# A change to a kernel

A Trainium2 kernel in Tile for eight cores. Each change is traced through the code before it is run; then its result is given, and at the end why.

## The inputs

From the reference program:

~~~python
kernel_name = 'mk_seq_preln_d1_jaxref_r8_56d71a'
_drawn_inputs = setup_float32
def setup_float32(seed: int=0):
    np.random.seed(seed)
    _w = jnp.asarray
    def _L0_attn_setup():
        import math
        import jax, jax.numpy as jnp
        import numpy as np
        B, T, H = (2, 256, 128)
        NH, WINDOW = (16, 32)
        HD = H // NH
        key = jax.random.key(0)
        ks = jax.random.split(key, 4)
        x = jax.random.normal(ks[0], (B, T, H), dtype=jnp.float32)
        W_qkv = jax.random.normal(ks[1], (H, 3 * H), dtype=jnp.float32) * (1.0 / math.sqrt(H))
        b_qkv = jnp.zeros((3 * H,), dtype=jnp.float32)
        W_out = jax.random.normal(ks[2], (H, H), dtype=jnp.float32) * (1.0 / math.sqrt(H))
        b_out = jnp.zeros((H,), dtype=jnp.float32)
        return {'x': x, 'W_qkv': W_qkv, 'b_qkv': b_qkv, 'W_out': W_out, 'b_out': b_out}
    _L0_attn_in = _L0_attn_setup()
    def _L0_ffn_setup():
        import jax, jax.numpy as jnp
        import numpy as np
        DIM = 128
        HID = 512
        E = 8
        TOPK = 2
        ALPHA = 2.0
        B, T = (1, 256)
        DOWN_SCALE = 0.01
        key = jax.random.key(0)
        ks = jax.random.split(key, 8)
        s = 1.0 / np.sqrt(DIM)
        sh = 1.0 / np.sqrt(HID)
        return {'x': jax.random.normal(ks[0], (B, T, DIM), jnp.float32), 'w_router': jax.random.uniform(ks[1], (DIM, E), jnp.float32, -s, s), 'w_up': jax.random.uniform(ks[2], (E - 1, DIM, HID), jnp.float32, -s, s), 'w_gate': jax.random.uniform(ks[3], (E - 1, DIM, HID), jnp.float32, -s, s), 'w_down': jax.random.normal(ks[4], (E - 1, HID, DIM), jnp.float32) * DOWN_SCALE, 'ws_up': jax.random.uniform(ks[5], (DIM, HID), jnp.float32, -s, s), 'ws_gate': jax.random.uniform(ks[6], (DIM, HID), jnp.float32, -s, s), 'ws_down': jax.random.normal(ks[7], (HID, DIM), jnp.float32) * DOWN_SCALE}
    _L0_ffn_in = _L0_ffn_setup()
    _d = {'L0_attn_x': _L0_attn_in['x'], 'L0_attn_W_qkv': _L0_attn_in['W_qkv'], 'L0_attn_b_qkv': _L0_attn_in['b_qkv'], 'L0_attn_W_out': _L0_attn_in['W_out'], 'L0_attn_b_out': _L0_attn_in['b_out'], 'L0_ffn_w_router': _L0_ffn_in['w_router'], 'L0_ffn_w_up': _L0_ffn_in['w_up'], 'L0_ffn_w_gate': _L0_ffn_in['w_gate'], 'L0_ffn_w_down': _L0_ffn_in['w_down'], 'L0_ffn_ws_up': _L0_ffn_in['ws_up'], 'L0_ffn_ws_gate': _L0_ffn_in['ws_gate'], 'L0_ffn_ws_down': _L0_ffn_in['ws_down']}
    _x0 = _d['L0_attn_x']
    _d['L0_attn_x'] = jax.random.normal(jax.random.fold_in(jax.random.key(0), 1), (8, 512, 128), dtype=_x0.dtype)
    del _x0
    return _d
def setup_float32(seed=0):
    import zlib
    import numpy as np
    out = dict(_drawn_inputs(seed))
    spreads = {'L0_attn_b_qkv': (0.0, 0.1), 'L0_attn_b_out': (0.0, 0.1)}
    factors = {'L0_ffn_w_router': 3.015,
     'L0_ffn_w_up': 2.869,
     'L0_ffn_w_gate': 2.977,
     'L0_ffn_w_down': 2.875}
    for name, (base, spread) in spreads.items():
        noise = np.random.default_rng([zlib.crc32(name.encode()), seed]).standard_normal(out[name].shape)
        drawn = base * np.exp(spread * noise) if base else spread * noise
        out[name] = jnp.asarray(drawn.astype(out[name].dtype))
    for name, factor in factors.items():
        out[name] = (out[name] * factor).astype(out[name].dtype)
    return out
def setup_inputs():
    return {k: jnp.asarray(v).astype(jnp.bfloat16) for k, v in setup_float32(0).items()}
~~~

## The kernel

This version passes the check below.

~~~python
import numpy as np
import ml_dtypes
import concourse.bass as bass
import concourse.tile as tile
from concourse import mybir
F32 = mybir.dt.float32
F16 = mybir.dt.float16
BF16 = mybir.dt.bfloat16
I32 = mybir.dt.int32
ACT = mybir.ActivationFunctionType
OP = mybir.AluOpType
AX = mybir.AxisListType
NEG = -1e30
def input_shard_spec():
    return {"L0_attn_x": (("core_a", "core_b", "hbm"), None, None)}
def _consts():
    p = np.arange(128)
    c = p // 32
    qq = p % 32
    k = np.arange(64)
    ident = np.eye(128)
    mask = np.where((k[None] >= qq[:, None] + 1) & (k[None] <= qq[:, None] + 32), 0.0, NEG)
    mask0 = np.where((k[None] >= 32) & (mask == 0.0), 0.0, NEG)
    irep = (qq[:, None] == np.arange(32)[None]).astype(np.float64)
    hm = ((qq[:, None] // 8) == np.arange(4)[None]).astype(np.float64)
    aneg = np.where((p % 8 == 0)[:, None], -1.0, 0.0) * np.ones((1, 64))
    tri = (p[:, None] >= p[None, :]).astype(np.float64)
    ones = np.ones((128, 128))
    iota = np.ones((128, 1)) * np.arange(256)[None]
    c16a = np.concatenate([ident, hm, aneg], axis=1).astype(np.float16)
    c16 = np.concatenate([tri, ones, iota], axis=1).astype(np.float16)
    cbf = np.concatenate([ident, mask, mask0, irep], axis=1).astype(ml_dtypes.bfloat16)
    return c16a, c16, cbf
def kernel(tc: tile.TileContext, ins: dict, outs: list) -> None:
    nc = tc.nc
    x = ins["L0_attn_x"]
    out = outs[0]
    c16a_np, c16_np, cbf_np = _consts()
    c16a_d = nc.inline_tensor(c16a_np, name="c16a")
    c16_d = nc.inline_tensor(c16_np, name="c16")
    cbf_d = nc.inline_tensor(cbf_np, name="cbf")
    from contextlib import ExitStack
    with ExitStack() as es:
        sb = es.enter_context(tc.tile_pool(name="sb", bufs=1))
        wk = es.enter_context(tc.tile_pool(name="wk", bufs=2))
        ps = es.enter_context(tc.tile_pool(name="ps", bufs=1, space=bass.MemoryType.PSUM))
        es_u0 = ExitStack()
        ps_u0 = es_u0.enter_context(tc.tile_pool(name="ps_u0", bufs=1, space=bass.MemoryType.PSUM))
        es_pro = ExitStack()
        ps_pro = es_pro.enter_context(tc.tile_pool(name="ps_pro", bufs=1, space=bass.MemoryType.PSUM))
        es_ms = ExitStack()
        es_ms.enter_context(tc.manual_schedule())
        ones32 = sb.tile([128, 16], F32, name="ones32")
        nc.vector.memset(ones32[:], 1.0)
        dummy = sb.tile([1, 2], F32, name="dummy")
        nc.scalar.activation(out=dummy[:, 0:1], in_=ones32[0:1, 0:1], func=ACT.Exp)
        xn_t = sb.tile([128, 2, 2, 128], BF16, name="x_nat")
        xr = x[0, :, :].rearrange("(h p j) d -> p h j d", h=2, p=128)
        nc.sync.dma_start(out=xn_t[:, 0, :, :], in_=xr[:, 0, :, :])
        c16a = sb.tile([128, c16a_np.shape[1]], F16, name="c16as")
        nc.scalar.dma_start(out=c16a[:], in_=c16a_d[:, :])
        nc.sync.dma_start(out=xn_t[:, 1, :, :], in_=xr[:, 1, :, :])
        wqkv = sb.tile([128, 384], BF16, name="wqkv")
        nc.sync.dma_start(out=wqkv[:], in_=ins["L0_attn_W_qkv"][:, :])
        bcolb = sb.tile([128, 3], BF16, name="bcolb")
        nc.scalar.dma_start(out=bcolb[:], in_=ins["L0_attn_b_qkv"][:].rearrange("(c p) -> p c", p=128))
        cbf = sb.tile([128, cbf_np.shape[1]], BF16, name="cbfs")
        nc.scalar.dma_start(out=cbf[:], in_=cbf_d[:, :])
        wout = sb.tile([128, 128], BF16, name="wout")
        nc.sync.dma_start(out=wout[:], in_=ins["L0_attn_W_out"][:, :])
        bo = sb.tile([128, 128], BF16, name="bo")
        nc.sync.dma_start(out=bo[:], in_=ins["L0_attn_b_out"][:].unsqueeze(0).to_broadcast([128, 128]))
        wr = sb.tile([128, 8], BF16, name="wr")
        nc.sync.dma_start(out=wr[:], in_=ins["L0_ffn_w_router"][:, :])
        c16 = sb.tile([128, c16_np.shape[1]], F16, name="c16s")
        nc.sync.dma_start(out=c16[:], in_=c16_d[:, :])
        wu = sb.tile([128, 8, 512], BF16, name="wu")
        wg = sb.tile([128, 8, 512], BF16, name="wg")
        wd = sb.tile([128, 8, 4, 128], BF16, name="wd")
        nc.sync.dma_start(out=wu[:, 7, :], in_=ins["L0_ffn_ws_up"][:, :])
        nc.sync.dma_start(out=wg[:, 7, :], in_=ins["L0_ffn_ws_gate"][:, :])
        for e in range(7):
            nc.sync.dma_start(out=wu[:, e, :], in_=ins["L0_ffn_w_up"][e, :, :])
            nc.sync.dma_start(out=wg[:, e, :], in_=ins["L0_ffn_w_gate"][e, :, :])
        nc.sync.dma_start(out=wd[:, 7, :, :], in_=ins["L0_ffn_ws_down"][:, :].rearrange("(j p) d -> p j d", p=128))
        for e in range(7):
            nc.sync.dma_start(out=wd[:, e, :, :], in_=ins["L0_ffn_w_down"][e, :, :].rearrange("(j p) d -> p j d", p=128))
        id16 = c16a[:, 0:128]
        hm = c16a[:, 128:132]
        aneg = c16a[:, 132:196]
        idbf = cbf[:, 0:128]
        mask = cbf[:, 128:192]
        mask0 = cbf[:, 192:256]
        irep = cbf[:, 256:288]
        tri16 = c16[:, 0:128]
        ones16 = c16[:, 128:256]
        iota16 = c16[:, 256:512]
        SC = 1.0 / np.sqrt(8.0)
        PE = nc.tensor
        mhalf = sb.tile([128, 2], F32, name="mhalf")
        nc.gpsimd.memset(mhalf[:], -0.5)
        zero = sb.tile([128, 256], BF16, name="zero")
        nc.vector.memset(zero[:], 0.0)
        xnT = sb.tile([128, 544], F16, name="xnT")
        nc.vector.memset(xnT[:, 0:32], 0.0)
        qT = sb.tile([128, 512], F16, name="qT")
        kT = sb.tile([128, 544], F16, name="kT")
        nc.vector.memset(kT[:, 0:32], 0.0)
        Qz = sb.tile([128, 4, 512], F16, name="Qz")
        Kz = sb.tile([128, 4, 544], F16, name="Kz")
        nc.vector.memset(Kz[:, :, 0:32], 0.0)
        VW = sb.tile([128, 8, 2, 16, 9], F16, name="VW")
        nc.gpsimd.memset(VW[:], 0.0)
        m16s = []
        for n in range(4):
            mt_ = sb.tile([128, 288], F16, name=f"m16_{n}")
            nc.vector.memset(mt_[:], 0.0)
            m16s.append(mt_)
        x1 = sb.tile([128, 4, 128], F32, name="x1")
        rgs, xn2s, xn2Ts, xss = [], [], [], []
        for hf in range(2):
            xn2s.append(sb.tile([128, 2, 128], F16, name=f"xn2_{hf}"))
            xn2Ts.append(sb.tile([128, 256], F16, name=f"xn2T_{hf}"))
            xss.append(sb.tile([128, 512], BF16, name=f"xs_{hf}"))
            rg = sb.tile([1, 18], I32, name=f"rg_{hf}")
            nc.vector.memset(rg[:, 15:16], -1)
            nc.vector.memset(rg[:, 16:17], 1)
            nc.vector.memset(rg[:, 17:18], 2)
            rgs.append(rg)
        mines = [sb.tile([128, 2, 128], BF16, name=f"mine{k}") for k in range(2)]
        everys = [sb.tile([128, 8, 256], BF16, name=f"every{k}") for k in range(2)]
        hmx = sb.tile([128, 4, 256], F16, name="hmx")
        bcol = sb.tile([128, 3], F32, name="bcol")
        bqs = sb.tile([128, 1], F32, name="bqs")
        xb = sb.tile([128, 4, 128], F32, name="xb")
        iota8 = sb.tile([128, 8], F32, name="iota8")
        T = {}
        def ln_stats(src, hf, nm):
            st = wk.tile([128, 2, 6], F32, name="st" + nm, tag="st" + nm)
            mv = T["mv" + nm, hf] = wk.tile([128, 2, 2], F32, name="mv" + nm, tag="mv" + nm)
            for k in range(2):
                nc.vector.bn_stats(out=st[:, k, :], in_=src[:, k, :])
            for k in range(2):
                nc.vector.bn_aggr(out=mv[:, k, :], in_=st[:, k, :])
            ve = wk.tile([128, 2], F32, name="ve" + nm, tag="ve" + nm)
            nc.vector.tensor_scalar(out=ve[:], in0=mv[:, :, 1], scalar1=1e-5, scalar2=None, op0=OP.add)
            T["ve" + nm, hf] = ve
            if nm == "a":
                ln_pow(hf, nm)
        def ln_pow(hf, nm):
            ve = T["ve" + nm, hf]
            rs = T["rs" + nm, hf] = wk.tile([128, 2], F32, name="rs" + nm, tag="rs" + nm)
            nc.gpsimd.tensor_tensor(out=rs[:], in0=ve[:], in1=mhalf[:], op=OP.pow)
        def ln_norm(src, dst, hf, nm):
            mv, rs = T["mv" + nm, hf], T["rs" + nm, hf]
            for k in range(2):
                nc.vector.tensor_scalar(out=dst[:, k, :], in0=src[:, k, :], scalar1=mv[:, k, 0:1],
                                        scalar2=rs[:, k:k + 1], op0=OP.subtract, op1=OP.mult)
        def warm(ap, n):
            for _ in range(n):
                nc.tensor.matmul(ap, lhsT=zero[:, 0:128], rhs=zero[:], start=True, stop=True)
        def p_bias():
            nc.vector.tensor_copy(out=bcol[:], in_=bcolb[:])
            nc.vector.tensor_scalar(out=bqs[:], in0=bcol[:, 0:1], scalar1=SC, scalar2=None, op0=OP.mult)
        def p_hmx():
            for g in range(4):
                nc.scalar.activation(out=hmx[:, g, :], in_=zero[:], func=ACT.Identity, bias=hm[:, g:g + 1])
        def p_norm(hf):
            xn = T["xn", hf] = wk.tile([128, 2, 128], F16, name="xn", tag="xn")
            ln_norm(xn_t[:, hf, :, :], xn, hf, "a")
        def p_T(hf):
            tp = ps.tile([128, 2, 128], F16, name="tp", tag="psA")
            for j in range(2):
                nc.tensor.transpose(out=tp[:, j, :], in_=T["xn", hf][:, j, :], identity=id16)
            nc.scalar.activation(out=xnT[:, 32 + 256 * hf:288 + 256 * hf].rearrange("d (p j) -> d j p", j=2), in_=tp[:],
                                 func=ACT.Copy)
        def p_qk(hf):
            ks = slice(32 + 256 * hf, 288 + 256 * hf)
            pk = T["pk", hf] = ps_pro.tile([128, 256], F32, name="pk", tag=f"pk{hf}")
            pq = T["pq", hf] = ps_pro.tile([128, 256], F32, name="pq", tag=f"pq{hf}")
            nc.tensor.matmul(pk[:], lhsT=wqkv[:, 128:256], rhs=xnT[:, ks], start=True, stop=True)
            nc.tensor.matmul(pq[:], lhsT=wqkv[:, 0:128], rhs=xnT[:, ks], start=True, stop=True)
        def p_q(hf):
            o, pq = qT[:, 256 * hf:256 * hf + 256], T["pq", hf]
            if hf == 0:
                nc.vector.tensor_scalar(out=o, in0=pq[:], scalar1=bcol[:, 0:1], scalar2=SC, op0=OP.add, op1=OP.mult)
            else:
                nc.scalar.activation(out=o, in_=pq[:], func=ACT.Identity, bias=bqs[:], scale=SC)
        def p_k(hf):
            nc.scalar.activation(out=kT[:, 32 + 256 * hf:288 + 256 * hf], in_=T["pk", hf][:], func=ACT.Identity,
                                 bias=bcol[:, 1:2])
        def p_kz(hf, part=None):
            lo, n = (0, 256) if part is None else (128 * part, 128)
            ks = slice(32 + 256 * hf + lo, 32 + 256 * hf + lo + n)
            nc.vector.tensor_tensor(out=Kz[:, :, ks], in0=kT[:, ks].unsqueeze(1).to_broadcast([128, 4, n]),
                                    in1=hmx[:, :, 0:n], op=OP.mult)
        def p_qz(hf):
            cs = slice(256 * hf, 256 * hf + 256)
            nc.gpsimd.tensor_tensor(out=Qz[:, :, cs], in0=qT[:, cs].unsqueeze(1).to_broadcast([128, 4, 256]), in1=hmx[:],
                                    op=OP.mult)
        def p_v(hf):
            pv = ps.tile([128, 4, 16, 8], F32, name="pv", tag=("psB", "psA")[hf])
            for p4 in range(4):
                base = xnT[:, 64 * (4 * hf + p4):64 * (4 * hf + p4) + 96]
                for par in range(2):
                    nc.tensor.matmul(pv[64 * par:64 * par + 64, p4, :, :].rearrange("p a b -> p (a b)"),
                                     lhsT=base[:, 32 * par:32 * par + 64], rhs=wqkv[:, 256:384], start=True, stop=True)
            T["pv", hf] = pv
        def p_vwd(hf):
            pv = T["pv", hf]
            nc.vector.tensor_copy(out=VW[0:64, 4 * hf:4 * hf + 4, 0, :, 0:8], in_=pv[0:64])
        def p_vwa(hf):
            pv = T["pv", hf]
            nc.scalar.activation(out=VW[64:128, 4 * hf:4 * hf + 4, 1, :, 0:8], in_=pv[64:128], func=ACT.Copy)
        Ss, Mzs, PTs, Os = {}, {}, {}, {}
        UN = [(i, rp) for i in range(4) for rp in range(2)]
        def a_S(n, k=0):
            i, rp = UN[n]
            u = Ss[n] = (ps_att if n % 3 else ps_u0).tile([128, 2, 512], F32, name="U", tag="U")
            warm(u[:, 0, 0:256], k)
            for kind in range(2):
                for c in range(4):
                    b = 4 * i + c
                    mk = mask0 if b == 0 else mask
                    for rl in range(2):
                        rr = slice(64 * rp + 32 * rl, 64 * rp + 32 * rl + 32)
                        o = u[32 * c:32 * c + 32, rl, 0:256].rearrange("p (g k) -> p g k", g=4)
                        if kind == 0:
                            l, r = qT[rr, 32 * b:32 * b + 32], Kz[rr, :, 32 * b:32 * b + 64]
                        else:
                            l, r = irep[rr, :], mk[rr, :].unsqueeze(1).to_broadcast([32, 4, 64])
                        nc.tensor.matmul(o, lhsT=l, rhs=r, start=(kind == 0), stop=(kind == 1),
                                         tile_position=(rr.start, 32 * c))
        def a_R(n):
            nc.vector.tensor_reduce(out=m16s[n % 4][:, 0:288].rearrange("p (g x) -> p g x", x=72)[:, :, 0:64].rearrange(
                "p g (r y) -> p r g y", y=32)[:, :, :, 0], in_=Ss[n][:, :, 0:256].rearrange("p r (g k) -> p r g k", g=4),
                axis=AX.X, op=OP.max)
        def a_M(n):
            rp = UN[n][1]
            u = Ss[n]
            hp = slice(64 * rp, 64 * rp + 64)
            for g in range(4):
                nc.tensor.matmul(u[hp, g // 2, 128 * (g % 2):128 * (g % 2) + 128],
                                 lhsT=m16s[n % 4][:, 64 * g:64 * g + 64], rhs=id16, start=True, stop=True,
                                 tile_position=(0, 64 * rp))
        def a_Z(n):
            rp = UN[n][1]
            hp = slice(64 * rp, 64 * rp + 64)
            mz = Mzs[n] = wk.tile([128, 4, 128], F16, name="Mz", tag=f"Mz{rp}")
            nc.scalar.activation(out=mz[hp, :, :].rearrange("p (b g) q -> p b (g q)", b=2), in_=Ss[n][hp, :, 0:256], func=ACT.Copy)
        def a_T(n):
            i, rp = UN[n]
            u = Ss[n]
            for prl in range(2):
                for kind in range(3):
                    for par in range(2):
                        for rl in range(2):
                            c = 2 * prl + par
                            b = 4 * i + c
                            mk = mask0 if b == 0 else mask
                            rr = slice(64 * rp + 32 * rl, 64 * rp + 32 * rl + 32)
                            o = u[64 * par:64 * par + 64, rl, 256 + 128 * prl:384 + 128 * prl].rearrange("p (g q) -> p g q", g=4)
                            if kind == 0:
                                l, r = kT[rr, 32 * b:32 * b + 64], Qz[rr, :, 32 * b:32 * b + 32]
                            elif kind == 1:
                                l, r = mk[rr, :], irep[rr, :].unsqueeze(1).to_broadcast([32, 4, 32])
                            else:
                                l, r = aneg[rr, :], Mzs[n][rr, :, 32 * c:32 * c + 32]
                            nc.tensor.matmul(o, lhsT=l, rhs=r, start=(kind == 0), stop=(kind == 2),
                                             tile_position=(rr.start, 64 * par))
        def a_E(n):
            rp = UN[n][1]
            PTs[n] = wk.tile([128, 2, 2, 4, 32], F16, name="PT", tag="PT", bufs=4)
            nc.scalar.activation(out=PTs[n][:].rearrange("p r a g q -> p r (a g q)"), in_=Ss[n][:, :, 256:512], func=ACT.Exp)
        def a_V(n):
            i, rp = UN[n]
            hf, il = i // 2, i % 2
            if hf not in Os:
                Os[hf] = ps.tile([128, 2, 16, 9], F32, name="O", tag="psB")
            for hl in range(8):
                h = 8 * rp + hl
                for a in range(2):
                    p4 = 2 * il + a
                    nc.tensor.matmul(Os[hf][32 * p4:32 * p4 + 32, :, h, :], lhsT=PTs[n][:, hl // 4, a, hl % 4, :],
                                     rhs=VW[:, 4 * hf + p4, :, h, :], start=True, stop=True, tile_position=(0, 32 * p4))
        def t_norm(hf):
            O = Os[hf]
            rec = wk.tile([128, 2, 16], F32, name="rec", tag="rec")
            nc.vector.reciprocal(out=rec[:], in_=O[:, :, :, 8])
            On = T["On", hf] = wk.tile([128, 2, 16, 8], F16, name="On", tag="On")
            nc.vector.tensor_tensor(out=On[:].rearrange("p a h d -> p (a h) d"),
                                    in0=O[:, :, :, 0:8].rearrange("p a h d -> p (a h) d"),
                                    in1=rec[:].rearrange("p a h -> p (a h)").unsqueeze(2).to_broadcast([128, 32, 8]),
                                    op=OP.mult)
        def pst(hf, shape, dt, name):
            t = T[name, hf] = ps.tile(shape, dt, name=name, tag="ps" + "AB"[hf])
            return t
        def t_tT(hf):
            ot = pst(hf, [128, 2, 128], F16, "ot")
            for par in range(2):
                nc.tensor.transpose(out=ot[:, par, :], in_=T["On", hf][:, par, :, :].rearrange("p h d -> p (h d)"), identity=id16)
        def t_OT(hf):
            OT = T["OT", hf] = wk.tile([128, 256], F16, name="OT", tag="OT")
            nc.scalar.activation(out=OT[:].rearrange("f (a b q) -> f b a q", a=4, b=2),
                                 in_=T["ot", hf][:].rearrange("f b (a q) -> f b a q", a=4), func=ACT.Identity, bias=bcol[:, 2:3])
        def t_out(hf):
            op_ = pst(hf, [128, 2, 128], F32, "op")
            for j in range(2):
                nc.tensor.matmul(op_[:, j, :], lhsT=T["OT", hf][:].rearrange("f (p j) -> f j p", j=2)[:, j, :], rhs=wout[:],
                                 start=True, stop=True)
        def t_xh(hf):
            xh = T["xh", hf] = wk.tile([128, 2, 128], F16, name="xh", tag="xh")
            nc.vector.tensor_tensor(out=xh[:], in0=T["op", hf][:], in1=xb[:, 2 * hf:2 * hf + 2, :], op=OP.add)
        def t_x1(hf):
            nc.vector.tensor_tensor(out=x1[:, 2 * hf:2 * hf + 2, :], in0=T["op", hf][:], in1=xb[:, 2 * hf:2 * hf + 2, :], op=OP.add)
        def t_tph(hf):
            tph = pst(hf, [128, 2, 128], F16, "tph")
            for j in range(2):
                nc.tensor.transpose(out=tph[:, j, :], in_=T["xh", hf][:, j, :], identity=id16)
        def t_xT(hf):
            xT = T["xT", hf] = wk.tile([128, 256], F16, name="xT", tag="xT")
            nc.scalar.activation(out=xT[:], in_=T["tph", hf][:].rearrange("d j p -> d (j p)"), func=ACT.Copy)
        def r_w1():
            wm = T["wm", 0] = ps.tile([128, 8], F32, name="wm", tag="psA")
            nc.tensor.matmul(wm[:], lhsT=ones16, rhs=wr[:], start=True, stop=True)
        def r_w2():
            wrf = sb.tile([128, 8], F32, name="wrf")
            nc.vector.scalar_tensor_tensor(out=wrf[:], in0=T["wm", 0][:], scalar=-1.0 / 128, in1=wr[:], op0=OP.mult, op1=OP.add)
            nc.vector.tensor_copy(out=wrc[:, 0, :], in_=wrf[:])
            nc.vector.tensor_tensor(out=wrc[:, 1, :], in0=wrf[:], in1=wrc[:, 0, :], op=OP.subtract)
        def r_lg(hf):
            lg = pst(hf, [128, 2, 8], F32, "lg")
            for j in range(2):
                for k in range(2):
                    nc.tensor.matmul(lg[:, j, :], lhsT=T["xT", hf][:, 128 * j:128 * j + 128], rhs=wrc[:, k, :],
                                     start=(k == 0), stop=(k == 1))
        def r_top(hf):
            lg = T["lg", hf]
            mx = T["mx", hf] = wk.tile([128, 2, 8], F32, name="mx", tag="mx")
            ix = wk.tile([128, 2, 8], mybir.dt.uint32, name="ix", tag="ix")
            for j in range(2):
                nc.vector.max(out=mx[:, j, :], in_=lg[:, j, :])
            for j in range(2):
                nc.vector.max_index(out=ix[:, j, :], in_max=mx[:, j, :], in_values=lg[:, j, :])
            oh = T["oh", hf] = wk.tile([128, 8, 2], F16, name="oh", tag="oh")
            nc.vector.tensor_tensor(out=oh[:].rearrange("p e j -> p j e"), in0=iota8[:].unsqueeze(1).to_broadcast([128, 2, 8]),
                                    in1=ix[:, :, 0:1].to_broadcast([128, 2, 8]), op=OP.is_equal)
        def r_ls(hf):
            ls = T["ls", hf] = wk.tile([128, 2, 8], F32, name="ls", tag="ls")
            nc.vector.tensor_tensor(out=ls[:], in0=T["lg", hf][:], in1=T["mx", hf][:, :, 0:1].to_broadcast([128, 2, 8]), op=OP.subtract)
        def r_lr(hf):
            lr = T["lr", hf] = wk.tile([128, 2, 8], F32, name="lr", tag="lr")
            nc.vector.tensor_tensor(out=lr[:], in0=T["ls", hf][:], in1=T["rsb", hf][:].unsqueeze(2).to_broadcast([128, 2, 8]), op=OP.mult)
        def r_TR(hf):
            TR = pst(hf, [128, 2, 16], F32, "TR")
            ohf = T["oh", hf][:].rearrange("p e j -> p (e j)")
            nc.tensor.matmul(TR[:, 0, :], lhsT=ones16, rhs=ohf, start=True, stop=True)
            nc.tensor.matmul(TR[:, 1, :], lhsT=tri16, rhs=ohf, start=True, stop=True)
        def r_sa(hf):
            TR = T["TR", hf]
            incl = T["incl", hf] = wk.tile([128, 8, 2], F32, name="incl", tag="incl")
            nc.vector.tensor_tensor_scan(out=incl[:].rearrange("p e j -> p (e j)"), data0=ones32[:], data1=TR[:, 0, :],
                                         initial=0.0, op0=OP.mult, op1=OP.add)
            cnt = T["cnt", hf] = wk.tile([1, 8], F32, name="cnt", tag="cnt")
            posr = T["posr", hf] = wk.tile([128, 8, 2], F32, name="posr", tag="posr")
            nc.vector.tensor_reduce(out=cnt[:], in_=TR[0:1, 0, :].rearrange("p (e j) -> p e j", j=2), axis=AX.X, op=OP.add)
            nc.vector.tensor_tensor(out=posr[:].rearrange("p e j -> p (e j)"), in0=incl[:].rearrange("p e j -> p (e j)"),
                                    in1=TR[:, 1, :], op=OP.subtract)
        def r_sb(hf):
            incl, cnt, posr, oh, rg = T["incl", hf], T["cnt", hf], T["posr", hf], T["oh", hf], rgs[hf]
            st = wk.tile([1, 8], F32, name="st_", tag="st_")
            g1 = wk.tile([1, 8], F32, name="g1", tag="g1")
            st2 = wk.tile([1, 8], F32, name="st2", tag="st2")
            posm = wk.tile([128, 8, 2], F32, name="posm", tag="posm")
            pos = T["pos", hf] = wk.tile([128, 2], F32, name="pos", tag="pos")
            perm = T["perm", hf] = wk.tile([128, 2, 256], F16, name="perm", tag="perm")
            nc.vector.tensor_tensor(out=st[:], in0=incl[0:1, :, 1], in1=cnt[:], op=OP.subtract)
            nc.vector.tensor_tensor(out=posm[:], in0=posr[:], in1=oh[:], op=OP.mult)
            nc.vector.tensor_scalar(out=g1[:], in0=cnt[:], scalar1=1.0, scalar2=None, op0=OP.min)
            nc.vector.tensor_scalar(out=rg[:, 0:8], in0=cnt[:], scalar1=1.0, scalar2=None, op0=OP.max)
            nc.vector.tensor_reduce(out=pos[:], in_=posm[:].rearrange("p e j -> p j e"), axis=AX.X, op=OP.add)
            nc.vector.scalar_tensor_tensor(out=st2[:], in0=st[:], scalar=255.0, in1=g1[:], op0=OP.add, op1=OP.mult)
            nc.vector.tensor_scalar(out=perm[:, 0, :], in0=iota16, scalar1=pos[:, 0:1], scalar2=None, op0=OP.is_equal)
            nc.vector.tensor_scalar(out=perm[:, 1, :], in0=iota16, scalar1=pos[:, 1:2], scalar2=None, op0=OP.is_equal)
            nc.vector.tensor_scalar(out=rg[:, 8:15], in0=st2[:, 0:7], scalar1=1.0, scalar2=None, op0=OP.add)
        def t_nm(hf):
            ln_norm(x1[:, 2 * hf:2 * hf + 2, :], xn2s[hf], hf, "b")
        def t_tp(hf):
            tp2 = pst(hf, [128, 2, 128], F16, "tp2")
            for j in range(2):
                nc.tensor.transpose(out=tp2[:, j, :], in_=xn2s[hf][:, j, :], identity=id16)
        def t_xS(hf):
            nc.scalar.activation(out=xss[hf][:, 0:256], in_=T["tp2", hf][:].rearrange("d j p -> d (j p)"), func=ACT.Copy)
        def r_xp(hf):
            xp = pst(hf, [128, 256], F32, "xp")
            for j in range(2):
                nc.tensor.matmul(xp[:], lhsT=xn2s[hf][:, j, :], rhs=T["perm", hf][:, j, :], start=(j == 0), stop=(j == 1))
        def r_xg(hf):
            nc.scalar.activation(out=xss[hf][:, 256:512], in_=T["xp", hf][:], func=ACT.Copy)
        def r_regs(hf):
            _, vals = nc.values_load_multi_w_load_instructions(
                rgs[hf][:], engines=[mybir.EngineType.PE], min_val=-1, max_val=512,
                skip_runtime_bounds_check_because="counts and starts of 256 slots, at most 511 by construction")
            vm1, v1, v2 = vals[15], vals[16], vals[17]
            sr = [PE.shape_register(8 * hf + i) for i in range(8)]
            shp = [[(v1, vals[e]), (vals[8 + e], v2), (v1, v1), (v1, v1)] for e in range(7)]
            shp.append([(vm1, vals[7]), (v1, v1), (v1, v1), (v1, v1)])
            PE.move_shape(sr[4:8], shp[4:8])
            PE.move_shape(sr[0:4], shp[0:4])
            T["sr", hf] = sr
        def r_s1(hf):
            th = wk.tile([128, 16], F32, name="th", tag="th")
            nc.scalar.activation(out=th[:], in_=T["lr", hf][:].rearrange("p j e -> p (j e)"), func=ACT.Tanh, scale=0.5)
            den = T["den", hf] = wk.tile([128, 16], F32, name="den", tag="den")
            nc.scalar.activation(out=den[:], in_=th[:], func=ACT.Copy, scale=-1.0, bias=1.0)
        def r_s2(hf):
            rden = wk.tile([128, 16], F32, name="rden", tag="rden")
            nc.vector.reciprocal(out=rden[:], in_=T["den", hf][:])
            esum = wk.tile([128, 2], F32, name="esum", tag="esum")
            nc.vector.tensor_reduce(out=esum[:], in_=rden[:].rearrange("p (j e) -> p j e", j=2), axis=AX.X, op=OP.add)
            es4 = wk.tile([128, 2], F32, name="es4", tag="es4")
            nc.vector.tensor_scalar(out=es4[:], in0=esum[:], scalar1=-4.0, scalar2=None, op0=OP.add)
            p2 = T["p2", hf] = wk.tile([128, 2], F32, name="p2", tag="p2")
            nc.vector.reciprocal(out=p2[:], in_=es4[:])
        def r_s3(hf):
            permp = T["permp", hf] = wk.tile([128, 2, 256], BF16, name="permp", tag="permp")
            for j in range(2):
                nc.vector.tensor_scalar(out=permp[:, j, :], in0=iota16, scalar1=T["pos", hf][:, j:j + 1],
                                        scalar2=T["p2", hf][:, j:j + 1], op0=OP.is_equal, op1=OP.mult)
        def r_s4(hf):
            ptp = pst(hf, [128, 2, 256], BF16, "ptp")
            for j in range(2):
                for sblk in range(2):
                    nc.tensor.transpose(out=ptp[:, sblk, 128 * j:128 * j + 128],
                                        in_=T["permp", hf][:, j, 128 * sblk:128 * sblk + 128], identity=idbf)
        def r_pT(hf):
            permT = T["permT", hf] = wk.tile([128, 2, 256], BF16, name="permT", tag="permT")
            nc.scalar.activation(out=permT[:], in_=T["ptp", hf][:], func=ACT.Copy)
        def rev(ap):
            return ap[:, ::-1]
        def f_GU(hf, c, m):
            sr, xs = T["sr", hf], xss[hf]
            nm = ("G", "Up")[m]
            if (nm, hf, c) not in T:
                T[nm, hf, c] = ps_f.tile([128, 512], F32, name=nm, tag=nm)
            t = T[nm, hf, c]
            W, bank = (wg, wu)[m], t[:]
            nc.tensor.matmul(rev(bank[:, 256:512]).shape_from_register(sr[7]), lhsT=W[:, 7, 128 * c:128 * c + 128],
                             rhs=rev(zero[:]).shape_from_register(sr[7]), start=True, stop=True)
            for e in range(7):
                nc.tensor.matmul(bank.shape_from_register(sr[e]), lhsT=W[:, e, 128 * c:128 * c + 128],
                                 rhs=xs[:].shape_from_register(sr[e]), start=True, stop=True)
            nc.tensor.matmul(bank[:, 0:256], lhsT=W[:, 7, 128 * c:128 * c + 128], rhs=xs[:, 0:256], start=True, stop=True)
        def f_sg(hf, c):
            sg = T["sg", hf, c] = wk.tile([128, 512], BF16, name="sg", tag="sg")
            nc.scalar.activation(out=sg[:], in_=T["G", hf, c][:], func=ACT.Silu)
        def f_h(hf, c):
            if ("h", hf) not in T:
                T["h", hf] = wk.tile([128, 4, 512], BF16, name="h", tag="h")
            nc.vector.tensor_tensor(out=T["h", hf][:, c, :], in0=T["sg", hf, c][:], in1=T["Up", hf, c][:], op=OP.mult)
        def f_d(hf, c):
            sr, h = T["sr", hf], T["h", hf]
            if c == 0:
                yT = T["yT", hf] = ps_f.tile([128, 512], F32, name="yT", tag="yT", bufs=1)
                T["po", hf] = ps_f.tile([128, 2, 128], F32, name="po", tag="po", bufs=1)
                nc.tensor.matmul(rev(yT[:, 256:512]).shape_from_register(sr[7]), lhsT=wd[:, 7, 0, :],
                                 rhs=rev(zero[:]).shape_from_register(sr[7]), start=True, stop=False, skip_group_check=True)
            yT, po = T["yT", hf], T["po", hf]
            for e in range(7):
                nc.tensor.matmul(yT[:].shape_from_register(sr[e]), lhsT=wd[:, e, c, :],
                                 rhs=h[:, c, :].shape_from_register(sr[e]), start=False, stop=(c == 3), skip_group_check=True)
            for j in range(2):
                nc.tensor.matmul(po[:, j, :], lhsT=h[:, c, 128 * j:128 * j + 128], rhs=wd[:, 7, c, :],
                                 start=(c == 0 and j == 0), stop=False, skip_group_check=True)
        def f_yA(hf):
            ysT = T["ysT", hf] = wk.tile([128, 256], BF16, name="ysT", tag="ysT")
            nc.scalar.activation(out=ysT[:], in_=T["yT", hf][:, 256:512], func=ACT.Copy)
        def f_yp(hf):
            yp = pst(hf, [128, 2, 128], BF16, "yp")
            for sblk in range(2):
                nc.tensor.transpose(out=yp[:, sblk, :], in_=T["ysT", hf][:, 128 * sblk:128 * sblk + 128], identity=idbf)
        def f_ys(hf):
            ys = T["ys", hf] = wk.tile([128, 2, 128], BF16, name="ys", tag="ys")
            nc.vector.tensor_copy(out=ys[:], in_=T["yp", hf][:])
        def f_po(hf):
            po = T["po", hf]
            for j in range(2):
                for sblk in range(2):
                    nc.tensor.matmul(po[:, j, :], lhsT=T["permT", hf][:, sblk, 128 * j:128 * j + 128], rhs=T["ys", hf][:, sblk, :],
                                     start=False, stop=(sblk == 1), skip_group_check=True)
        def f_fin(hf):
            nc.vector.tensor_tensor(out=mines[hf][:], in0=T["po", hf][:], in1=x1[:, 2 * hf:2 * hf + 2, :], op=OP.add)
        wrc = sb.tile([128, 2, 8], F16, name="wrc")
        wrm = ps.tile([128, 512], F32, name="wrm", tag="psB")
        def w_(k):
            warm(wrm[:, 0:256], k)
        def send(hf):
            ev, mn = everys[hf], mines[hf]
            with tc.collective(replica_groups=[list(range(8))], shared_outs=[ev[:]], sems=1) as cc:
                (recv,) = cc.sems
                cc.remote_dma_broadcast_einops(ev[:], mn[:].rearrange("p k d -> p (k d)"), remote_sem=recv, repeat="R p f -> S p R f")
                cc.wait_inc(recv, 16, acquire=[ev[:]])
        def store(hf):
            for k in range(2):
                eng = (nc.sync, nc.scalar)[k]
                eng.dma_start(out=out[4 * k:4 * k + 4, 256 * hf:256 * hf + 256, :].rearrange("r (p j) d -> p r (j d)", p=128),
                              in_=everys[hf][:, 4 * k:4 * k + 4, :])
        w_(18)
        p_hmx()
        ln_stats(xn_t[:, 0, :, :], 0, "a")
        ln_stats(xn_t[:, 1, :, :], 1, "a")
        nc.gpsimd.memset(VW[0:64, :, 0, :, 8:9], 1.0)
        nc.gpsimd.memset(VW[64:128, :, 1, :, 8:9], 1.0)
        p_norm(0); p_T(0); p_norm(1)
        p_bias()
        w_(3)
        p_qk(0); p_k(0); p_q(0); p_T(1); p_kz(0, 0); p_qz(0)
        w_(2)
        p_qk(1); p_k(1); p_q(1)
        es_pro.close()
        es_att = ExitStack()
        ps_att = es_att.enter_context(tc.tile_pool(name="ps_att", bufs=2, space=bass.MemoryType.PSUM))
        def f_tab():
            nc.scalar.activation(out=dummy[:, 1:2], in_=ones32[0:1, 0:1], func=ACT.Silu)
        def f_wa():
            if ("G", 0, 0) not in T:
                T["G", 0, 0] = ps_f.tile([128, 512], F32, name="G", tag="G")
            warm(T["G", 0, 0][:, 0:256], 1)
        def f_xb():
            nc.gpsimd.tensor_tensor(out=xb[:], in0=xn_t[:].rearrange("p h j d -> p (h j) d"),
                                    in1=bo[:].unsqueeze(1).to_broadcast([128, 4, 128]), op=OP.add)
        def f_io():
            nc.vector.tensor_copy(out=iota8[:], in_=iota16[:, 0:8])
        single = dict(k1=lambda: p_k(1), q1=lambda: p_q(1), Kz01=lambda: p_kz(0, 1), Kz10=lambda: p_kz(1, 0),
                      Kz11=lambda: p_kz(1, 1), Qz1=lambda: p_qz(1), tab=f_tab, xb=f_xb, io8=f_io, w1=r_w1, w2=r_w2, wa=f_wa)
        of_unit = dict(S=lambda n: a_S(n, 2), R=a_R, M=a_M, Z=a_Z, T=a_T, E=a_E, V=a_V)
        of_half = dict(pv=p_v, VWd=p_vwd, VWa=p_vwa, N=t_norm, tT=t_tT, OT=t_OT, out=t_out, xh=t_xh, x1=t_x1, tph=t_tph,
                       xT=t_xT, lg=r_lg, top=r_top, ls=r_ls, lr=r_lr, TR=r_TR, sa=r_sa, sb=r_sb,
                       st=lambda hf: ln_stats(x1[:, 2 * hf:2 * hf + 2, :], hf, "b"), pw=lambda hf: ln_pow(hf, "b"), nm=t_nm, tp=t_tp, xS=t_xS, xp=r_xp,
                       xg=r_xg, rg=r_regs, s1=r_s1, s2=r_s2, s3=r_s3, s4=r_s4, pT=r_pT, yA=f_yA, yp=f_yp, ys=f_ys, po=f_po)
        of_chunk = dict(G=lambda h, c: f_GU(h, c, 0), U=lambda h, c: f_GU(h, c, 1), sg=f_sg, h=f_h, d=f_d)
        order = """
        io8 S0 Kz01 S1 R0 Qz1 pv0 R1 M0 VWa0 S2 Kz10 Z0 VWd0 M1 pv1 Z1 Kz11 xb T0 R2 T1 E0 VWd1 M2 E1 S3 Z2 V0
        S4 R3 VWa1 V1 M3 R4 T2 Z3 w1 M4 E2 w2 T3 Z4 V2 S5 E3 T4 R5 V3 S6 E4 N0 S7 R6 tT0 M5 R7 OT0 M6 Z5 out0
        M7 Z6 xh0 V4 T5 x10 Z7 st0 tph0 T6 xT0 E5 lg0 pw0 T7 E6 top0 V5 E7 V6 ls0 lr0 nm0 TR0 tab wa V7 N1 sa0
        wa wa wa wa wa wa wa wa tT1 sb0 wa tp0 OT1 xS0 wa out1 xh1 wa wa xp0 x11 xg0 st1 wa wa tph1 xT1 wa wa
        wa wa lg1 pw1 rg0 G00 top1 U00 sg00 ls1 G01 lr1 nm1 U01 sg01 h00 TR1 G02 s11 h01 sg02 U02 G03 sa1 U03
        sb1 sg03 tp1 d00 xS1 d01 s10 h02 xp1 rg1 h03 xg1 G10 s20 U10 sg10 G11 s30 U11 sg11 h10 d02 d03 h11 s40
        yA0 G12 s21 pT0 U12 sg12 yp0 ys0 h12 po0 G13 fin0 U13 s31 sg13 d10 d11 h13 s41 d12 pT1 d13 yA1 yp1 ys1
        po1 fin1
        """.split()
        ps_f = None
        for name in order:
            key = name.rstrip("0123456789")
            arg = name[len(key):]
            if ps_f is None and (name == "wa" or key == "G"):
                es_att.close()
                es_u0.close()
                ps_f = es.enter_context(tc.tile_pool(name="ps_f", bufs=2, space=bass.MemoryType.PSUM))
            if name in single:
                single[name]()
            elif name[:-1] in of_half:
                of_half[name[:-1]](int(name[-1]))
            elif name[:3] == "fin":
                f_fin(int(name[3:]))
                send(int(name[3:]))
            elif key in of_unit and len(arg) == 1:
                of_unit[key](int(arg))
            else:
                of_chunk[key](int(arg[0]), int(arg[1]))
        store(0)
        store(1)
        es_ms.close()
~~~

## The check

Each version is built for the chip and then run in the instruction-level simulator with its race detector on. The run must end, and the outputs must be finite and agree with the reference within bounds. A version can fail by a data race, a semaphore race, a deadlock, NaN or inf, wrong values, a read of memory that it has not written, or a refusal by the build. The simulator fills memory that was never written with NaN and refuses most reads of bytes that still belong to an earlier tile. Tile gives a tile its slot at its first write; tiles of one tag take their slots in the order in which the code first writes them, while other ready work may be reordered; a deadlock over slots is found when the kernel is built.

## Change 1, to the kernel above

~~~diff
--- before.py
+++ after.py
@@ -246,7 +246,7 @@
         def a_Z(n):
             rp = UN[n][1]
             hp = slice(64 * rp, 64 * rp + 64)
-            mz = Mzs[n] = wk.tile([128, 4, 128], F16, name="Mz", tag=f"Mz{rp}")
+            mz = Mzs[n] = wk.tile([128, 4, 128], F16, name="Mz", tag=f"Mz{rp}", bufs=4)
             nc.scalar.activation(out=mz[hp, :, :].rearrange("p (b g) q -> p b (g q)", b=2), in_=Ss[n][hp, :, 0:256], func=ACT.Copy)
         def a_T(n):
             i, rp = UN[n]
@@ -270,7 +270,7 @@
                                              tile_position=(rr.start, 64 * par))
         def a_E(n):
             rp = UN[n][1]
-            PTs[n] = wk.tile([128, 2, 2, 4, 32], F16, name="PT", tag="PT", bufs=4)
+            PTs[n] = wk.tile([128, 2, 2, 4, 32], F16, name="PT", tag="PT", bufs=8)
             nc.scalar.activation(out=PTs[n][:].rearrange("p r a g q -> p r (a g q)"), in_=Ss[n][:, :, 256:512], func=ACT.Exp)
         def a_V(n):
             i, rp = UN[n]
@@ -505,6 +505,8 @@
                 eng = (nc.sync, nc.scalar)[k]
                 eng.dma_start(out=out[4 * k:4 * k + 4, 256 * hf:256 * hf + 256, :].rearrange("r (p j) d -> p r (j d)", p=128),
                               in_=everys[hf][:, 4 * k:4 * k + 4, :])
+        for nm in ("pk1", "pq1"):
+            T[nm] = ps_pro.tile([128, 256], F32, name=nm, tag=nm)
         w_(18)
         p_hmx()
         ln_stats(xn_t[:, 0, :, :], 0, "a")
@@ -533,24 +535,24 @@
             nc.vector.tensor_copy(out=iota8[:], in_=iota16[:, 0:8])
         single = dict(k1=lambda: p_k(1), q1=lambda: p_q(1), Kz01=lambda: p_kz(0, 1), Kz10=lambda: p_kz(1, 0),
                       Kz11=lambda: p_kz(1, 1), Qz1=lambda: p_qz(1), tab=f_tab, xb=f_xb, io8=f_io, w1=r_w1, w2=r_w2, wa=f_wa)
-        of_unit = dict(S=lambda n: a_S(n, 2), R=a_R, M=a_M, Z=a_Z, T=a_T, E=a_E, V=a_V)
+        of_unit = dict(S=a_S, R=a_R, M=a_M, Z=a_Z, T=a_T, E=a_E, V=a_V)
         of_half = dict(pv=p_v, VWd=p_vwd, VWa=p_vwa, N=t_norm, tT=t_tT, OT=t_OT, out=t_out, xh=t_xh, x1=t_x1, tph=t_tph,
                        xT=t_xT, lg=r_lg, top=r_top, ls=r_ls, lr=r_lr, TR=r_TR, sa=r_sa, sb=r_sb,
                        st=lambda hf: ln_stats(x1[:, 2 * hf:2 * hf + 2, :], hf, "b"), pw=lambda hf: ln_pow(hf, "b"), nm=t_nm, tp=t_tp, xS=t_xS, xp=r_xp,
                        xg=r_xg, rg=r_regs, s1=r_s1, s2=r_s2, s3=r_s3, s4=r_s4, pT=r_pT, yA=f_yA, yp=f_yp, ys=f_ys, po=f_po)
         of_chunk = dict(G=lambda h, c: f_GU(h, c, 0), U=lambda h, c: f_GU(h, c, 1), sg=f_sg, h=f_h, d=f_d)
         order = """
-        io8 S0 Kz01 S1 R0 Qz1 pv0 R1 M0 VWa0 S2 Kz10 Z0 VWd0 M1 pv1 Z1 Kz11 xb T0 R2 T1 E0 VWd1 M2 E1 S3 Z2 V0
-        S4 R3 VWa1 V1 M3 R4 T2 Z3 w1 M4 E2 w2 T3 Z4 V2 S5 E3 T4 R5 V3 S6 E4 N0 S7 R6 tT0 M5 R7 OT0 M6 Z5 out0
-        M7 Z6 xh0 V4 T5 x10 Z7 st0 tph0 T6 xT0 E5 lg0 pw0 T7 E6 top0 V5 E7 V6 ls0 lr0 nm0 TR0 tab wa V7 N1 sa0
-        wa wa wa wa wa wa wa wa tT1 sb0 wa tp0 OT1 xS0 wa out1 xh1 wa wa xp0 x11 xg0 st1 wa wa tph1 xT1 wa wa
-        wa wa lg1 pw1 rg0 G00 top1 U00 sg00 ls1 G01 lr1 nm1 U01 sg01 h00 TR1 G02 s11 h01 sg02 U02 G03 sa1 U03
-        sb1 sg03 tp1 d00 xS1 d01 s10 h02 xp1 rg1 h03 xg1 G10 s20 U10 sg10 G11 s30 U11 sg11 h10 d02 d03 h11 s40
-        yA0 G12 s21 pT0 U12 sg12 yp0 ys0 h12 po0 G13 fin0 U13 s31 sg13 d10 d11 h13 s41 d12 pT1 d13 yA1 yp1 ys1
-        po1 fin1
+        Kz01 xb S0.0 io8 pv1 R0 S1.0 VWa1 Qz1 Kz11 M0 R1 S2.3 Z0 VWd1 M1 T0 R2 Z1 Kz10 E0 T1 S3.2 E1 M2 R3
+        S4.2 Z2 M3 R4 T2 Z3 w1 M4 E2 w2 T3 Z4 pv0 E3 T4 VWd0 S6.1 E4 S5.4 VWa0 R6 V0 V1 R5 V2 V3 M6 N0 M5 Z6
+        S7.2 Z5 tT0 R7 OT0 out0 M7 x10 T5 Z7 st0 T6 E5 T7 xh0 E6 pw0 tph0 V6 V4 xT0 nm0 V5 E7 lg0 tab top0 V7
+        N1 ls0 lr0 tT1 TR0 OT1 sa0 s10 sb0 out1 tp0 wa xS0 wa xh1 wa xp0 x11 st1 tph1 xg0 rg0 G00 xT1 s20 pw1
+        U00 sg00 s30 G01 h00 lg1 U01 sg01 top1 G02 U02 ls1 h01 sg02 TR1 s40 sa1 G03 pT0 lr1 U03 nm1 sg03 d00
+        h02 d01 tp1 h03 d02 xS1 sb1 d03 yA0 s11 yp0 xp1 ys0 rg1 s21 xg1 po0 G10 s31 U10 sg10 fin0 G11 U11 h10
+        sg11 G12 U12 h11 sg12 G13 U13 h12 sg13 s41 d10 h13 pT1 d11 d12 d13 yA1 yp1 ys1 po1 fin1
         """.split()
         ps_f = None
         for name in order:
+            name, _, k = name.partition(".")
             key = name.rstrip("0123456789")
             arg = name[len(key):]
             if ps_f is None and (name == "wa" or key == "G"):
@@ -565,7 +567,7 @@
                 f_fin(int(name[3:]))
                 send(int(name[3:]))
             elif key in of_unit and len(arg) == 1:
-                of_unit[key](int(arg))
+                of_unit[key](int(arg), *([int(k)] if k else []))
             else:
                 of_chunk[key](int(arg[0]), int(arg[1]))
         store(0)
~~~

### Trace

1. The hunks, in order.
   - `a_Z`: tags `Mz0` and `Mz1` go from the pool's 2 buffers to `bufs=4` (SBUF).
   - `a_E`: tag `PT` goes from `bufs=4` to `bufs=8`.
   - New loop before `w_(18)`: two `ps_pro` tiles stored as `T["pk1"]` and `T["pq1"]`, tags `pk1` and `pq1`.
   - `S=a_S` replaces the lambda that gave two warm matmuls.
   - `order` is rewritten, with `S` tokens carrying a `.k` suffix.
   - `name.partition(".")`, and the call `of_unit[key](int(arg), *([int(k)] if k else []))`.

2. Space. `PT` holds 2·2·4·32·2 = 1024 B per partition, so four more slots add 4 KiB. `Mz` holds 4·128·2 = 1024 B, and two tags with two more slots each add 4 KiB. The largest residents are `wu`, `wg`, `wd` and the two `everys` at 8 KiB apiece for the first three and 4 KiB each for the last two. The total stays far below the 208 KiB usable.

3. The new `ps_pro` tiles. `p_qk(1)` makes its own tile with `tag=f"pk{hf}"`, that is `pk1`, a one-slot tag. Could the earlier tile hold that slot for ever? No line writes or reads `T["pk1"]`; consumers use the key `("pk", hf)`. A slot is given at the first write, so the unused tile never takes one. Banks before `es_pro.close()`: `psA`, `psB` (2), `U` in `ps_u0` (two 2 KiB banks), `pk0 pq0 pk1 pq1` (4), making 8. The shape is equal, so the tag does not grow.

4. Parsing. `"S0.0"` gives `name="S0"`, `k="0"`; the string is truthy, so `a_S(0, 0)` runs. `"S5.4"` gives `a_S(5, 4)`. `"Kz10"`, `"io8"`, `"w1"` match `single` first. `"x10"` gives `name[:-1]="x1"`, `"s41"` gives `"s4"`; `"h00"` falls to `of_chunk` since `"h0"` is in no table. Every `S`, `R`, `M`, `Z`, `T`, `E`, `V` 0–7 occurs, and every half and chunk step occurs for both halves.

5. `a_S` with `k=0`: does anything rely on the warm write? `kind == 0` matmuls with `start=True` cover quadrants c = 0..3, `rl` 0 and 1, columns 0:256. `a_R` reads exactly `Ss[n][:, :, 0:256]`, so all is written. Row tile 64·rp+32·rl goes to bank `rl`, so no two row tiles of one unit share a bank. The Trainium skill warns (PSUM page) that a second `first_mm` in one bank and quadrant clears the first group's bits; each (c, rl) is its own quadrant and bank, so kind 1 still adds.

6. Slots of `U`. `ps_u0` (one buffer) serves S0, S3, S6; `ps_att` (two) serves S1, S2, S4, S5, S7. S6 now precedes S5. The last reader is `E`.
   - S3 needs E0: "E0 T1 S3.2".
   - S4 needs E1: "E1 M2 R3 S4.2".
   - S6 needs E3: "E3 T4 VWd0 S6.1".
   - S5 needs E2, far earlier; S7 needs E4: "E4 S5.4 … S7.2".
   No first write waits on a later instruction.

7. Data into the units. S0 and S1 read `Kz` up to column 160: `p_kz(0, 0)` and the zeroed pad. S2, S3 read 128..288: `Kz01` is the first token. S4, S5 read 256..416: `Kz10` stands before E0. S6, S7 read up to 544: `Kz11` follows `Qz1`. T4 needs `Qz1`, issued before R1. `m16s[n % 4]`: R4 reuses entry 0 after M0, R6 entry 2 after M2, R5 entry 1 after M1, R7 entry 3 after M3. Each chain R, M, Z, T, E holds; for unit 5: R5, M5, Z5, T5, E5; for 6: R6, M6, Z6, T6, E6.

8. V0 now follows E4, so five `PT` tiles live at once. With four slots E4 would have waited on V0 later in the text; `bufs=8` closes this question. `Mz0` takes units 0, 2, 4, 6 in four slots. `a_Z` writes only `hp` rows and `a_T` reads `rr` inside the same 64 rows.

9. `psA` (one slot): tp, pv1, wm, ot0, op0, tph0, lg0, TR0, tp2, xp0, ptp0, yp0. VWa1 and VWd1 read pv1 before w1. w2 reads wm before tT0. x10 now precedes xh0, yet both precede tph0. top0 and ls0 precede TR0; sa0 precedes tp0; xS0 precedes xp0; xg0 precedes s40; pT0 precedes yp0.

10. `psB`: wrm, pv0, O0, O1, ot1, onward. VWd0 and VWa0 precede V0, and V0–V3 precede N0, which precedes V6. V6 runs before V4; both write their own heads and quadrants of one `Os[1]` tile, each with `start=True` and nothing accumulated, so order does not matter. V7 precedes N1, N1 precedes tT1. x11 and xh1 precede tph1; ls1 and top1 precede TR1; sa1 precedes tp1; sb1 and xS1 precede xp1; xg1 precedes s41.

11. `ps_f` opens at the first `wa`, after E7, so `U` readers are all earlier. G, Up: G02 after sg00, U02 after h00, U10 after h02, U11 after h03, G13 after sg11, U13 after h11. `sg` tag, two slots: sg02 after h00, sg10 after h02, sg13 after h11. yT and po, one slot each: d10 follows yA0 and fin0.

12. Sources of moved reads. lr0 follows pw0; s10 follows lr0; s20, s30 follow s10 and sb0. rg0 follows sb0 and precedes G00; rg1 follows sb1 and precedes G10, using shape registers 8–15 while half 0's d03 is already issued. lr1 follows pw1; nm1 precedes tp1; s11, s21, s31 come in that order. `xb` reads `bo` earlier, but Tile orders it behind the DMA.

13. Weighing. No place produced a fault. The riskiest change is V0 behind E4, closed by `bufs=8`; next is S6 ahead of S5, closed by E3 standing before S6. The stray `pk1` and `pq1` tiles are never written and so take no slot. The forecast is that the reorder builds, runs to the end and gives the same values.

Verdict before the run: it passes the check (chance of passing: 88 in 100).

### Result

The version passed the check.

## Why change 1 passed

A near version deadlocked:

~~~text
concourse.bass_interp.DeadlockException: Deadlock detected!
Tile PT_600 (needed by I-601, InstActivation from kernel.py::274) is waiting for a slot of tag 'PT' (without tag= or offset=, a tile's tag is its name) of pool 'wk' (bufs=4); all of that tag's slots are held by PT_404, PT_449, PT_514, PT_555.
If the tiles on a line above must be live at the same time, raise bufs= for their tag or give some of them another tag.
Core 0, ins I-623, InstActivation from kernel.py::214 deadlocked waiting for instruction I-601, InstActivation from kernel.py::274 to start in instruction I-623
[cut]
~~~

From that version to this one:

~~~diff
--- before.py
+++ after.py
@@ -247,5 +247,5 @@
             rp = UN[n][1]
             hp = slice(64 * rp, 64 * rp + 64)
-            mz = Mzs[n] = wk.tile([128, 4, 128], F16, name="Mz", tag=f"Mz{rp}")
+            mz = Mzs[n] = wk.tile([128, 4, 128], F16, name="Mz", tag=f"Mz{rp}", bufs=4)
             nc.scalar.activation(out=mz[hp, :, :].rearrange("p (b g) q -> p b (g q)", b=2), in_=Ss[n][hp, :, 0:256], func=ACT.Copy)
         def a_T(n):
@@ -271,5 +271,5 @@
         def a_E(n):
             rp = UN[n][1]
-            PTs[n] = wk.tile([128, 2, 2, 4, 32], F16, name="PT", tag="PT", bufs=4)
+            PTs[n] = wk.tile([128, 2, 2, 4, 32], F16, name="PT", tag="PT", bufs=8)
             nc.scalar.activation(out=PTs[n][:].rearrange("p r a g q -> p r (a g q)"), in_=Ss[n][:, :, 256:512], func=ACT.Exp)
         def a_V(n):
~~~

The place most likely to break is the `PT` tag. In the new `order`, `E0`, `E1`, `E2`, `E3` and `E4` all stand before `V0`, because `pv0`, `VWd0` and `VWa0` moved late. Each `a_E` first writes a new `PT` tile, and only the matching `a_V` reads and frees it. So `E4` needs a fifth slot while four are still waiting for `V0` to `V3`.

With `bufs=4` that fifth activation waits for a slot, and the near version's message shows exactly this: `PT_600`, needed by I-601, waits on tag `PT`, whose slots are held by four tiles. I-623, another activation, is stuck behind I-601. It is likely the `VWa0` copy: in the text it is the next activation after `E4`, and `V0` reads the `VW` rows it writes. `V0` would free the first slot, which closes the cycle.

`bufs=8` in `a_E` gives every one of the eight units its own slot, so no `E` ever waits for a `V` to free a slot. The rule, from the message, is that tiles live together need as many slots in their tag. The `Mz` hunk is not named by the message: `Z0 T0 Z1 T1 Z2 T2 Z3 T3 Z4 T4 Z6 Z5 T5 Z7 T6 T7` keeps at most one `Mz0` tile and one `Mz1` tile live.

On a chip. No chip run of this version is shown, and a pass in the simulator leaves that open.

The trace in hindsight. The forecast was right. Step 8 decided it: five `PT` tiles live before `V0`, closed by `bufs=8`. It understated the smaller count, saying E4 "would have waited on V0 later in the text"; the run shows that wait is a deadlock.

Step 7's slot remark, "R6 entry 2 after M2, R5 entry 1 after M1", holds. Step 9 lists "ptp0" between xp0 and yp0, which matches `s40` and `yp0`. Step 2's 4 KiB for each of the two `everys` matches 8·256·2 = 4096 B, but they are not among the largest residents: `VW` takes 8·2·16·9·2 = 4608 B and `Kz` 4·544·2 = 4352 B. The total is still far below the limit.

Step 10 is wrong that V6 and V4 write "their own heads": both units have `rp` 0 and write heads 0 to 7, and only the quadrants (`p4` 2 and 3 against 0 and 1) keep them apart. Its conclusion stands. The other steps agree with the code. The result settles the doubts on the unused `pk1` and `pq1` tiles and on S6 standing before S5.

To carry over. When an instruction order is rewritten, count for each tag how many tiles are first written before the first one's last reader, and compare that with `bufs`; also check whether that reader depends on something queued behind the write that would wait.
